# Mamba state-space stage followed by multi-head attention over image feature maps

A Trainium2 kernel in Tile, and a series of changes to it. Each change is traced through the code, then its result is given.

The first stage cuts each image into tiles of 512 columns. For each tile `front` does the normalisation, convolution and projections, `step` the state scan, and `back` the output projection and MLP. Their work is collected as tasks in a `Plan`, which records dependencies per buffer part; `order` simulates the engines to fix an issue order, and `issue` emits it. A `Ring` such as `r_yn` stands for one tag of a pool: `room` admits a new buffer only in its turn (unless the ring is `free`) and only once the buffer `bufs` places back in `given` has no tasks left. Tile adds the semaphores and gives out the real slots, and three startup tiles (`w_dt32`, `pick32`, `perm`) borrow the `yn` tag before the planned tiles use it.

## The inputs

The reference program's inputs, by name, type and shape:

~~~text
x: float32 [2, 256, 64, 64]
L0_conv_gamma: float32 [256]
L0_conv_beta: float32 [256]
L0_conv_W_in: float32 [1024, 256]
L0_conv_conv_w: float32 [512, 1, 4]
L0_conv_conv_b: float32 [512]
L0_conv_W_xp: float32 [48, 512]
L0_conv_W_dt: float32 [512, 16]
L0_conv_b_dt: float32 [512]
L0_conv_A_log: float32 [512, 16]
L0_conv_D: float32 [512]
L0_conv_W_out: float32 [256, 512]
L0_conv_W1: float32 [1024, 256]
L0_conv_b1: float32 [1024]
L0_conv_W2: float32 [256, 1024]
L0_conv_b2: float32 [256]
L1_conv_qkv_w: float32 [768, 256]
L1_conv_qkv_b: float32 [768]
~~~

## The kernel

This version passes the check below. Parts that the changes do not touch are left out, as marked.

~~~python
import heapq
import itertools
import math
from contextlib import ExitStack
import concourse.bass as bass
import concourse.tile as tile
from concourse import mybir
from concourse._compat import with_exitstack
from concourse.masks import make_identity
F32 = mybir.dt.float32
F32R = mybir.dt.float32r
AF = mybir.ActivationFunctionType
ALU = mybir.AluOpType
AX = mybir.AxisListType
PSUM = bass.MemoryType.PSUM
DRAM = bass.MemoryType.DRAM
P = 128
T = 512
GROUP = 8
HEADS = 8
D = 32
QUAD = 4
KG = HEADS * D // P
EPS = 1e-5
def group_norm_scales(nc, small, psum, tag, stats, gmat, eps_t):
    out = []
    for k in range(stats.shape[1]):
        mv = small.tile([P, 2], F32, name="gn_mv")
        nc.vector.bn_aggr(mv, stats[:, k, :, :].rearrange("p a s -> p (a s)"))
        ps = psum.tile([P, T], F32, name="gn_mean_ps", tag=tag)
        nc.tensor.matmul(ps[:, 0:1], lhsT=gmat, rhs=mv[:, 0:1], start=True, stop=True)
        sc = small.tile([P, 2], F32, name="gn_sc", bufs=4)
        nc.vector.tensor_copy(sc[:, 0:1], ps[:, 0:1])
        d = small.tile([P, 1], F32, name="gn_d")
        nc.vector.tensor_sub(d, mv[:, 0:1], sc[:, 0:1])
        e = small.tile([P, 1], F32, name="gn_e")
        nc.vector.scalar_tensor_tensor(e, d, d, mv[:, 1:2], ALU.mult, ALU.add)
        ps2 = psum.tile([P, T], F32, name="gn_var_ps", tag=tag)
        nc.tensor.matmul(ps2[:, 0:1], lhsT=gmat, rhs=e, start=True, stop=True)
        sd = small.tile([P, 1], F32, name="gn_sd")
        nc.scalar.activation(sd, ps2[:, 0:1], AF.Sqrt, bias=eps_t)
        nc.vector.reciprocal(sc[:, 1:2], sd)
        out.append(sc)
    return out
class Slots:
    def __init__(self):
        self.now = 0
        self.waiting = []
    def start(self, slot, gen):
        self.waiting.append([slot, gen])
    def run(self):
        for entry in list(self.waiting):
            if entry[0] <= self.now:
                try:
                    entry[0] = self.now + (next(entry[1]) or 1)
                except StopIteration:
                    self.waiting.remove(entry)
        self.now += 1
class Ring:
    def __init__(self, pool, shape, name, bufs, dtype=F32, free=False):
        self.make = lambda: pool.tile(shape, dtype, name=name, tag=name, bufs=bufs)
        self.bufs, self.free = bufs, free
        self.asked = 0
        self.given = []
class Buf:
    def __init__(self, ring=None, parts=1, tile=None):
        self.ring, self.parts, self.tile = ring, parts, tile
        self.left, self.free, self.given = 0, 0.0, False
    def __getitem__(self, part):
        return (self, part)
class Plan:
    HANDOVER = 0.2
    TABLE = 1.3
    TABLES = {"exp": "natural_log_exp_and_others", "gelu": "gelu_and_others", "silu": "silu_and_others"}
    class Task:
        pass
    def __init__(self, nc):
        self.nc = nc
        self.tasks = []
        self.writer, self.readers = {}, {}
    @staticmethod
    def keys(items):
        for item in items:
            if isinstance(item, Buf):
                for part in range(item.parts):
                    yield item, part
            else:
                yield item
    def add(self, engine, due, cost, emit, reads=(), writes=(), tables=(), lands=0.0):
        if engine == "SP" and due < 32:
            cost = min(cost, 0.8)
        task = Plan.Task()
        task.engine, task.due, task.cost, task.emit = engine, due, cost, emit
        task.tables, task.lands, task.at = tables, lands, len(self.tasks)
        deps = set()
        reads, writes = list(self.keys(reads)), list(self.keys(writes))
        for key in reads:
            deps.add(self.writer.get(key))
        for key in writes:
            deps.add(self.writer.get(key))
            deps.update(self.readers.get(key, ()))
        for key in reads:
            self.readers.setdefault(key, []).append(task)
        for key in writes:
            self.writer[key], self.readers[key] = task, []
        deps -= {None, task}
        task.deps, task.behind = len(deps), []
        task.ready, task.start = 0.0, None
        for dep in deps:
            dep.behind.append(task)
        task.bufs = list({id(b): b for b, _ in reads + writes}.values())
        for buf in task.bufs:
            if buf.ring and not buf.left:
                buf.turn = buf.ring.asked
                buf.ring.asked += 1
            buf.left += 1
        self.tasks.append(task)
    def room(self, task, now):
        for buf in task.bufs:
            ring = buf.ring
            if not ring or buf.given:
                continue
            if not ring.free and len(ring.given) < buf.turn:
                return False
            if len(ring.given) >= ring.bufs:
                old = ring.given[-ring.bufs]
                if old.left or old.free > now:
                    return False
        return True
    def order(self):
        waiting = {}
        for task in self.tasks:
            waiting.setdefault(task.engine, [])
            if not task.deps:
                waiting[task.engine].append(task)
        free = dict.fromkeys(waiting, 0.0)
        times, now = [0.0], 0.0
# ... lines 138 to 141 left out
        while len(out) < len(self.tasks):
# ... lines 143 to 145 left out
            for engine, tasks in waiting.items():
# ... lines 147 to 151 left out
                for task in tasks:
                    if task.ready <= now and task.due <= dues[oldest].due + HORIZON:
                        rank = (task.due + (SWITCH if task.tables and table not in task.tables else 0), task.at)
                        if (best is None or rank < best[0]) and self.room(task, now):
                            best = rank, task
# ... lines 157 to 159 left out
                tasks.remove(task)
                out.append(task)
                task.table = None
                end = now + task.cost
# ... lines 164 to 167 left out
                free[engine] = end
                done = end + task.lands
                heapq.heappush(times, end)
                heapq.heappush(times, now)
                task.new = [buf for buf in task.bufs if buf.ring and not buf.given]
                for buf in task.new:
                    buf.ring.given.append(buf)
                    buf.given = True
                for buf in task.bufs:
                    buf.left -= 1
# ... lines 178 to 180 left out
                for other in task.behind:
                    other.deps -= 1
                    other.ready = max(other.ready, done + (0 if other.engine == engine else self.HANDOVER))
                    if not other.deps:
                        waiting[other.engine].append(other)
                        heapq.heappush(times, other.ready)
        return out
    def issue(self):
        for task in self.order():
            if task.table:
                self.nc.scalar.preload_act_table_set(self.TABLES[task.table])
            for buf in task.new:
                buf.tile = buf.ring.make()
            task.emit()
SWITCH = 6
HORIZON = 24
QKV = 16
@with_exitstack
def mamba_stage(ctx, tc, xs, stats_out, consts, w, outs, scratch):
    nc = tc.nc
    ident, gmat, lnmat, eps_t = consts
    IMAGES = len(xs)
    C, L = xs[0].shape
    KC = C // P
    NT = L // T
    DI = w["conv_w"].shape[0]
    KD = DI // P
    R = w["W_dtT"].shape[0]
    NP = w["W_xpT"].shape[1]
    N = (NP - R) // 2
    HID = w["W1T"].shape[1]
    KH = HID // P
    TAPS = w["conv_w"].shape[2]
    HALO = TAPS - 1
    NQ = N // QUAD
    PQ = P // QUAD
    LOW = 64
    NS = LOW + NP
    wp = ctx.enter_context(tc.tile_pool(name="l0w", bufs=1))
    sb = ctx.enter_context(tc.tile_pool(name="l0s", bufs=2))
    dr = ctx.enter_context(tc.tile_pool(name="l0d", bufs=2, space=DRAM))
    ps = ctx.enter_context(tc.tile_pool(name="l0ps", bufs=2, space=PSUM))
    def ring(name, bufs, n=1, pool=None, rows=P, dtype=F32, free=False):
        return Ring(pool or sb, [rows, T] if n == 1 else [rows, n, T], name, bufs, dtype, free)
    mm = ring("mm", 3, pool=ps, free=True)
    r_yn, r_u, r_z = ring("yn", 3, KC), ring("u", KD + 1), ring("z", KD)
    r_xm = Ring(sb, [P, HALO + T], "xm", 3)
    r_tmp = ring("tmp", 3, free=True)
    r_lw, r_dt = ring("lw", 2), ring("dt", 2)
    r_dtr, r_dtur = ring("dt_rep", 4, 2), ring("dtu_rep", 4, 2)
    r_b, r_c = ring("b", NQ), ring("c", NQ)
    r_da0, r_da1 = ring("da0", 3), ring("da1", 2, pool=ps)
    r_bn, r_dbu1 = ring("bn", 2, pool=ps), ring("dbu1", 3)
    r_h, r_y = ring("h", 5, 2), ring("y", 1, pool=ps)
    r_proj, r_bc = ring("proj", 2), ring("bc", 1, rows=NP)
    r_hid, r_xb = ring("hid", 1, KH), ring("x_back", 1, KC)
    r_gn = Ring(sb, [P, 8], "gn", 2)
    plan = Plan(nc)
    add = plan.add
    def image_tile(x, t):
        return x.rearrange("(k p) l -> p k l", p=P)[:, :, bass.ts(t, T)]
    stats_in = [wp.tile([P, KC, NT, nc.vector.BN_STATS_DIM], F32, name=f"stats_in{b}") for b in range(IMAGES)]
    stats_bufs = [Buf(parts=KC * NT, tile=s) for s in stats_in + stats_out]
    def first(b, t, due):
        xt = Buf(r_h)
        load = lambda: nc.sync.dma_start(xt.tile, image_tile(xs[b], t))
        stats = lambda k: nc.vector.bn_stats(stats_in[b][:, k, t, :], xt.tile[:, k, :])
        if b == 0:
            xt.tile = r_h.make()
            load()
            for k in range(KC):
                stats(k)
            return
        add("SP", due, 0.8, load, [], [xt], lands=3.0)
        for k in range(KC):
            add("DVE", due, 0.7, lambda k=k: stats(k), [xt], [stats_bufs[b][k * NT + t]])
    with tc.manual_schedule():
        for t in range(NT):
            first(0, t, 0)
    def load_rows(name, src, k):
        t = wp.tile([P, k, src.shape[1]], F32, name=name)
        nc.sync.dma_start(t, src.rearrange("(k p) f -> p k f", p=P))
        return t
    def load_vec(name, src, k):
        t = wp.tile([P, k], F32, name=name)
        nc.sync.dma_start(t, src.rearrange("(k p) -> p k", p=P))
        return t
    gamma = load_vec("gamma", w["gamma"], KC)
    beta = load_vec("beta", w["beta"], KC)
    conv_w = wp.tile([P, KD, TAPS], F32, name="conv_w")
    nc.sync.dma_start(conv_w, w["conv_w"].rearrange("(k p) o t -> p k (o t)", p=P))
    conv_b = load_vec("conv_b", w["conv_b"], KD)
    w_in = load_rows("w_in", w["W_inT"], KC)
    w_xp = load_rows("w_xp", w["W_xpT"], KD)
    b_dt = load_vec("b_dt", w["b_dt"], KD)
    neg_a = wp.tile([P, KD, QUAD, NQ], F32, name="neg_a")
    nc.sync.dma_start(neg_a, w["A_log"].rearrange("p (k j q) -> p k j q", k=KD, j=QUAD))
    w_dt32 = r_yn.make()[:R, 0, :]
    nc.sync.dma_start(w_dt32, w["W_dtT"])
    pick32 = r_yn.make()[:NS, 0, :]
    nc.sync.dma_start(pick32, w["pick"])
    d_vec = load_vec("d_vec", w["D"], KD)
    perm = r_yn.make()[:, 0, 0:P]
    nc.sync.dma_start(perm, w["perm"])
    sum4 = wp.tile([P, PQ], F32, name="sum4")
    nc.sync.dma_start(sum4, w["sum4"])
    b_1 = load_vec("b_1", w["b1"], KH)
    b_2 = load_vec("b_2", w["b2"], KC)
    nc.scalar.activation(neg_a, neg_a, AF.Exp)
    nc.vector.tensor_scalar_mul(neg_a, neg_a, -1.0)
    diag_d = wp.tile([P, KD, P], F32, name="diag_d")
    for k in range(KD):
        nc.vector.tensor_scalar_mul(diag_d[:, k, :], perm, d_vec[:, k : k + 1])
    taps = wp.tile([P, KD, TAPS, P], F32, name="taps")
# ... lines 295 to 297 left out
    w_dt = wp.tile([NS, 2, DI], F32R, name="w_dt")
    nc.gpsimd.memset(w_dt.bitcast(F32), 0.0)
    pick = wp.tile([NS, NQ, P], F32R, name="pick")
# ... lines 301 to 305 left out
    projs = [wp.tile([NS, T], F32R, name=f"proj{i}") for i in range(2)]
    for t in projs:
        nc.gpsimd.memset(t.bitcast(F32), 0.0)
    r_proj.make = itertools.cycle(projs).__next__
    w_out, w_1, w_2 = (
        wp.tile([P, k, C if name != "w_1" else HID], F32, name=name)
# ... lines 312 to 314 left out
    def load_late():
        nc.sync.dma_start(b_qkv, w["qkv_b"].rearrange("(k p) -> p k", p=P))
        for tile_, name in ((w_out, "W_outT"), (w_1, "W1T"), (w_2, "W2T")):
            nc.sync.dma_start(tile_, w[name].rearrange("(k p) f -> p k f", p=P))
    state = wp.tile([P, IMAGES, KD, QUAD, NQ], F32, name="state")
    nc.vector.memset(state, 0.0)
    halo = wp.tile([P, IMAGES, KD, HALO], F32, name="halo")
    nc.vector.memset(halo, 0.0)
    state_buf = Buf(parts=IMAGES * KD * QUAD * NQ, tile=state)
    halo_buf = Buf(parts=IMAGES * KD, tile=halo)
    scales = wp.tile([P, IMAGES + 1, KC, 2], F32, name="scales")
    scales_buf = Buf(parts=(IMAGES + 1) * KC, tile=scales)
    stored = [Buf() for _ in range(IMAGES * NT)]
    b_qkv = wp.tile([P, 3 * KC], F32, name="b_qkv")
    def matmul(out, pairs):
        for i, (lhsT, rhs) in enumerate(pairs):
            nc.tensor.matmul(out, lhsT=lhsT, rhs=rhs, start=(i == 0), stop=(i == len(pairs) - 1))
# ... lines 332 to 334 left out
        out = scales_buf[b * KC + k]
        def aggregate():
            nc.vector.bn_aggr(s.tile[:, 0:2], (stats_in + stats_out)[b][:, k, :, :].rearrange("p a s -> p (a s)"))
        def spread():
            nc.vector.tensor_copy(s.tile[:, 2:3], p1.tile[:, 0:1])
            nc.vector.tensor_sub(s.tile[:, 3:4], s.tile[:, 0:1], s.tile[:, 2:3])
            nc.vector.scalar_tensor_tensor(
                s.tile[:, 4:5], s.tile[:, 3:4], s.tile[:, 3:4], s.tile[:, 1:2], ALU.mult, ALU.add
            )
        def root():
            nc.scalar.activation(s.tile[:, 5:6], p2.tile[:, 0:1], AF.Ln, bias=eps_t)
            nc.scalar.activation(scales[:, b, k, 1:2], s.tile[:, 5:6], AF.Exp, scale=-0.5)
        def shift():
            nc.vector.scalar_tensor_tensor(
                scales[:, b, k, 0:1], s.tile[:, 2:3], -1.0, scales[:, b, k, 1:2], ALU.mult, ALU.mult
            )
        add("DVE", due, 0.4, aggregate, [stats_bufs[b][k * NT + t] for t in range(NT)], [s])
        add("PE", due, 0.4, lambda: matmul(p1.tile[:, 0:1], [(gmat, s.tile[:, 0:1])]), [s], [p1])
        add("DVE", due, 0.6, spread, [p1], [s])
        add("PE", due, 0.4, lambda: matmul(p2.tile[:, 0:1], [(gmat, s.tile[:, 4:5])]), [s], [p2])
        add("ACT", due, 0.6, root, [p2], [s, out], ("exp",))
        add("DVE", due, 0.2, shift, [s], [out])
    class Tile:
        pass
    tiles = [Tile() for _ in range(IMAGES * NT)]
    STEPS = KD * NQ * 2
    def front(i):
        b, t = divmod(i, NT)
        d = tiles[i]
        due = i * STEPS
        yn = d.yn = Buf(r_yn, KC)
        def norm(k):
            y = yn.tile[:, k, :]
            nc.scalar.activation(y, y, AF.Identity, bias=scales[:, b, k, 0:1], scale=scales[:, b, k, 1:2])
        add("SP", due - 46, 1.7, lambda: nc.sync.dma_start(yn.tile, image_tile(xs[b], t)), [], [yn], lands=3.3)
        for k in range(KC):
            add("ACT", due - 41, 0.75, lambda k=k: norm(k), [yn[k], scales_buf[b * KC + k]], [yn[k]])
        mean = Buf(mm)
        add("PE", due - 40, 1.8, lambda: matmul(mean.tile, [(lnmat, yn.tile[:, k, :]) for k in range(KC)]), [yn], [mean])
        sq = [Buf(r_tmp) for _ in range(KC)]
        var = Buf(mm)
        for k in range(KC):
            def centre(k=k):
                nc.vector.tensor_sub(yn.tile[:, k, :], yn.tile[:, k, :], mean.tile)
            add("DVE", due - 39, 0.7, centre, [mean], [yn[k]])
            square = lambda k=k: nc.scalar.activation(sq[k].tile, yn.tile[:, k, :], AF.Square)
            add("ACT", due - 38, 0.65, square, [yn[k]], [sq[k], var] if k == 0 else [sq[k]])
        def rstd():
            nc.scalar.activation(var.tile, var.tile, AF.Ln, bias=eps_t)
            nc.scalar.activation(var.tile, var.tile, AF.Exp, scale=-0.5)
        add("PE", due - 37, 1.9, lambda: matmul(var.tile, [(lnmat, s.tile) for s in sq]), sq, [var])
        add("ACT", due - 36, 1.25, rstd, [], [var], ("exp",))
        for k in range(KC):
            def scale(k=k):
                y = yn.tile[:, k, :]
                nc.vector.scalar_tensor_tensor(y, y, gamma[:, k : k + 1], var.tile, ALU.mult, ALU.mult)
            def shift(k=k):
                y = yn.tile[:, k, :]
                nc.scalar.activation(y, y, AF.Identity, bias=beta[:, k : k + 1])
            add("DVE", due - 35, 0.75, scale, [var], [yn[k]])
            add("ACT", due - 34, 0.75, shift, [], [yn[k]])
        d.u = [Buf(r_u) for _ in range(KD)]
        for k in range(KD):
            conv(d, b, k, due - 33 + 4 * k)
        pp, bc = Buf(mm), Buf(r_bc)
        proj = d.proj = Buf(r_proj)
        d.bc = Buf(parts=1)
        def project():
            matmul(pp.tile[:NP, :], [(w_xp[:, k, :], d.u[k].tile) for k in range(KD)])
        def halves():
            nc.vector.tensor_sub(proj.tile[LOW:NS, :], pp.tile[:NP, :], proj.tile[:NP, :].bitcast(F32))
        def store_bc():
            d.bc.tile = dr.tile([2 * N, T], F32, name="bc_dram")
            nc.sync.dma_start(d.bc.tile, bc.tile[R:NP, :])
        add("PE", due - 14, 3.6, project, d.u, [pp, proj, bc])
        add("ACT", due - 13, 0.6, lambda: nc.scalar.copy(proj.tile[:NP, :], pp.tile[:NP, :]), [pp], [proj])
        add("ACT", due - 13, 0.6, lambda: nc.scalar.copy(bc.tile, pp.tile[:NP, :]), [pp], [bc])
        add("SP", due - 12, 0.4, store_bc, [bc], [d.bc], lands=1.6)
        add("DVE", due - 12, 0.7, halves, [pp, proj], [proj])
        d.dt, d.dtu = [None] * KD, [None] * KD
        for k in range(KD):
            softplus(d, k, due - 12 + 3 * k + (4 if k else 0))
    def conv(d, b, k, due):
        px, pc, xm = Buf(mm), Buf(mm), Buf(r_xm, 2)
        h = halo_buf[b * KD + k]
        def project():
            matmul(px.tile, [(w_in[:, c, bass.ts(k, P)], d.yn.tile[:, c, :]) for c in range(KC)])
        def convolve():
            matmul(pc.tile, [(taps[:, k, j, :], xm.tile[:, j : j + T]) for j in range(TAPS)])
        def silu():
            nc.scalar.activation(d.u[k].tile, pc.tile, AF.Silu, bias=conv_b[:, k : k + 1])
        add("PE", due, 1.8, project, [d.yn], [px, xm])
        add("POOL", due, 0.2, lambda: nc.gpsimd.tensor_copy(xm.tile[:, 0:HALO], halo[:, b, k, :]), [h], [xm[0]])
        add("ACT", due + 1, 0.6, lambda: nc.scalar.copy(xm.tile[:, HALO:], px.tile), [px], [xm[1]])
# ... lines 429 to 431 left out
    def softplus(d, k, due):
# ... lines 433 to 435 left out
        def exps():
            nc.scalar.activation(dt.tile, pd.tile, AF.Relu, bias=bias)
            nc.scalar.activation(pd.tile, pd.tile, AF.Abs, bias=bias)
            nc.scalar.activation(pd.tile, pd.tile, AF.Exp, scale=-1.0)
        def logs():
            nc.scalar.activation(lw.tile, pd.tile, AF.Ln, bias=1.0)
            nc.scalar.activation(w1.tile, pd.tile, AF.Identity, bias=1.0)
        def rest():
            nc.vector.scalar_tensor_tensor(w1.tile, w1.tile, -1.0, pd.tile, ALU.add, ALU.subtract)
        def store(buf, src, name):
            buf.tile = dr.tile([P, T], F32, name=name, bufs=2 * KD)
            nc.sync.dma_start(buf.tile, src.tile)
# ... lines 448 to 452 left out
        add("POOL", due + 3, 1.27, lambda: nc.gpsimd.tensor_add(dt.tile, dt.tile, lw.tile), [lw], [dt])
        add("SP", due + 3.5, 0.9, lambda: store(d.dt[k], dt, "dt_dram"), [dt], [d.dt[k]], lands=2.0)
        add("POOL", due + 3.5, 1.27, lambda: nc.gpsimd.tensor_mul(lw.tile, dt.tile, d.u[k].tile), [dt, d.u[k]], [lw])
        add("SP", due + 4, 0.9, lambda: store(d.dtu[k], lw, "dtu_dram"), [lw], [d.dtu[k]], lands=2.0)
    def gate(d, k, due):
        pz, z = Buf(mm), Buf(r_z)
        d.z.append(z)
        def project():
            matmul(pz.tile, [(w_in[:, c, bass.ds(DI + k * P, P)], d.yn.tile[:, c, :]) for c in range(KC)])
        add("PE", due, 1.8, project, [d.yn], [pz, z])
        add("ACT", due + 1, 0.6, lambda: nc.scalar.activation(z.tile, pz.tile, AF.Silu), [pz], [z], ("silu",))
    def back(i):
        b, t = divmod(i, NT)
        d = tiles[i]
        due = (i + 1) * STEPS + 3
        yn = d.yn
        for m in range(KC):
            po = Buf(mm)
            def project(k, po=po, m=m):
                nc.tensor.matmul(
                    po.tile, lhsT=w_out[:, k, bass.ts(m, P)], rhs=d.z[k].tile, start=(k == 0), stop=(k == KD - 1)
                )
            for k in range(0, KD, 2):
                reads = d.z if k == 0 else d.z[k : k + 2]
                add("PE", due + 2 * m, 1.9, lambda k=k, project=project: (project(k), project(k + 1)), reads, [po])
            add(
                "DVE",
                due + 2 * m + 1,
                0.7,
                lambda m=m, po=po: nc.vector.tensor_add(yn.tile[:, m, :], yn.tile[:, m, :], po.tile),
                [po],
                [yn[m]],
            )
        hid = Buf(r_hid, KH)
        xt = Buf(r_xb, KC)
        add("SP", due + 6, 1.7, lambda: nc.sync.dma_start(xt.tile, image_tile(xs[b], t)), [], [xt], lands=3.3)
        for f in range(KH):
            ph = Buf(mm)
            def up(f=f, ph=ph):
                matmul(ph.tile, [(w_1[:, c, bass.ts(f, P)], yn.tile[:, c, :]) for c in range(KC)])
            def gelu(f=f, ph=ph):
                nc.scalar.activation(hid.tile[:, f, :], ph.tile, AF.Gelu, bias=b_1[:, f : f + 1])
            add("PE", due + 5 + 1.5 * f, 1.9, up, [yn], [ph, hid if f == 0 else hid[f]])
            add("ACT", due + 6 + 1.5 * f, 0.7, gelu, [ph], [hid[f]], ("gelu",))
        for m in range(KC):
            acc = Buf(mm)
            def down(f, acc=acc, m=m):
                if f == 0:
                    nc.tensor.matmul(acc.tile, lhsT=ident, rhs=yn.tile[:, m, :], start=True, stop=False)
                for f in (f, f + 1):
                    nc.tensor.matmul(
                        acc.tile, lhsT=w_2[:, f, bass.ts(m, P)], rhs=hid.tile[:, f, :], start=False, stop=(f == KH - 1)
                    )
            for f in range(0, KH, 2):
                reads = [hid, yn[m]] if f == 0 else [hid[f], hid[f + 1]]
                add("PE", due + 19 + 4 * m + f / 2, 2.7 if f == 0 else 1.8, lambda f=f, down=down: down(f), reads, [acc])
            def end(m=m, acc=acc):
                x = xt.tile[:, m, :]
                nc.vector.scalar_tensor_tensor(x, acc.tile, b_2[:, m : m + 1], x, ALU.add, ALU.add)
                nc.vector.bn_stats(stats_out[b][:, m, t, :], x)
            add("DVE", due + 24 + 4 * m, 1.45, end, [acc], [xt[m], stats_bufs[IMAGES + b][m * NT + t]])
        store = lambda: nc.sync.dma_start(image_tile(outs[b], t), xt.tile)
        add("SP", due + 29, 1.7, store, [xt], [stored[b * NT + t]], lands=3.3)
    def qkv(b, t, due):
        hid = Buf(r_hid, KH)
        halves = [hid[5], hid[6]]
        def flat(a, n):
            return hid.tile[:, a : a + n, :].rearrange("p a t -> p (a t)")
        def weights(c, at, n):
            return flat(0, 3)[:, c * 3 * C + at : c * 3 * C + at + n]
        def load_weights(c):
            nc.sync.dma_start(weights(c, 0, 3 * C), w["qkv_wT"][c * P : (c + 1) * P, :])
        def load():
            nc.sync.dma_start(hid.tile[:, 3:5, :], image_tile(outs[b], t))
        def norm(k):
            x = hid.tile[:, 3 + k, :]
            sc = scales[:, IMAGES + b, k, :]
            nc.scalar.activation(x, x, AF.Identity, bias=sc[:, 0:1], scale=sc[:, 1:2])
        add("SP", due, 1.7, load, [stored[b * NT + t]], [hid], lands=3.3)
        for c in range(KC):
            w_parts = [hid[0]] if c == 0 else [hid[1], hid[2]]
            add("SP", due + 1 + c, 1.3, lambda c=c: load_weights(c), [], w_parts, lands=3.0)
        for k in range(KC):
            add("ACT", due + 2, 0.75, lambda k=k: norm(k), [hid[3 + k], scales_buf[(IMAGES + b) * KC + k]], [hid[3 + k]])
        for n, (i, m) in enumerate(((1, 0), (1, 1), (0, 0), (0, 1))):
            pm = Buf(mm)
            def project(i=i, m=m, pm=pm):
                matmul(pm.tile, [(weights(c, i * C + m * P, P), hid.tile[:, 3 + c, :]) for c in range(KC)])
            def high(i=i, m=m, pm=pm):
                bias = b_qkv[:, i * KC + m : i * KC + m + 1]
                nc.scalar.activation(hid.tile[:, 5, :].bitcast(F32R), pm.tile, AF.Identity, bias=bias)
            def low(i=i, m=m, pm=pm):
                bias = b_qkv[:, i * KC + m : i * KC + m + 1]
                nc.vector.scalar_tensor_tensor(
                    hid.tile[:, 6, :].bitcast(F32R), pm.tile, bias, hid.tile[:, 5, :], ALU.add, ALU.subtract
                )
            def store(i=i, m=m):
                nc.sync.dma_start(
                    scratch.qk[b * KG + m, i, t].rearrange("s c h t -> (c h) s t"), hid.tile[:, 5:7, :]
                )
# ... lines 553 to 555 left out
            add("DVE", at + 1, 0.7, low, [pm, hid[5]], [hid[6]])
            add("SP", at + 1.5, 1.7, store, halves, [], lands=3.3)
        for j in range(0, T // P, 2):
            pv = Buf(mm)
            def project(j=j, pv=pv):
                for n in range(2):
                    rows = bass.ts(j + n, P)
                    matmul(pv.tile[:, bass.ts(n, C)], [(hid.tile[:, 3 + c, rows], weights(c, 2 * C, C)) for c in range(KC)])
            def store(j=j):
                for g in range(KG):
                    cs = t * (T // P) + j
                    nc.sync.dma_start(
                        scratch.v[b * KG + g, :, cs : cs + 2, :],
                        hid.tile[:, 7, :].rearrange("p (n g c) -> p g n c", n=2, g=KG)[:, g],
                    )
            at = due + 4 + 2.2 * j
            add("PE", at, 1.8, project, [hid[k] for k in range(5)], [pv, hid[7]])
            add("ACT", at + 0.5, 0.7, lambda pv=pv: nc.scalar.copy(hid.tile[:, 7, :], pv.tile), [pv], [hid[7]])
            add("SP", at + 1, 1.0, store, [hid[7]], [], lands=2.5)
    class Step:
        pass
    steps = {}
    def where(g):
        i, r = divmod(g, STEPS)
        k, r = divmod(r, NQ * 2)
        return i, k, r // 2, r % 2 * 2
    def pooled(g):
        return g % 4 != 3
    def load_rep(g, name, src, ring_):
        i, k, _, quarter = where(g)
        rep = Buf(ring_, 2)
        def load():
            rows = src.tile.rearrange("(c j) t -> c (j t)", j=QUAD)[:, quarter * T : (quarter + 2) * T]
            nc.sync.dma_start(rep.tile, rows.unsqueeze(1).to_broadcast([PQ, QUAD, 2 * T]))
        add("SP", g - 7, 1.7, load, [src], [rep], lands=3.3)
        return rep
    def load_row(g, ring_, at):
        i, _, qd, _ = where(g)
        row = Buf(ring_)
        def load():
            src = tiles[i].bc.tile[at + qd * QUAD : at + (qd + 1) * QUAD, :]
            nc.sync.dma_start(row.tile, src.partition_broadcast(PQ))
        add("SP", g - 5, 0.9, load, [tiles[i].bc], [row], lands=3.0)
        return row
    def step(g):
# ... lines 601 to 607 left out
        if k == 0 and quarter == 0:
            d.b.append(load_row(g, r_b, 0))
            d.c.append(load_row(g, r_c, N))
        dt, dtu, rows_b, rows_c = d.dt_rep[quarter], d.dtu_rep[quarter], d.b[qd], d.c[qd]
        states = [((b * KD + k) * QUAD + quarter + j) * NQ + qd for j in range(2)]
# ... lines 613 to 615 left out
        def decay(j):
            scale = neg_a[:, k, quarter + j, qd : qd + 1]
            nc.scalar.activation(da[j].tile, dt.tile[:, j, :], AF.Exp, scale=scale)
        def broadcast_b():
            matmul(bn.tile, [(pick[:, qd, :], d.proj.tile)])
        def times_b(engine, out, j, rows):
            engine.tensor_mul(out.tile, dtu.tile[:, j, :], rows.tile)
        def scan(j):
            dbu = dbu1 if j else bn
            initial = state[:, b, k, quarter + j, qd : qd + 1]
            nc.vector.tensor_tensor_scan(h.tile[:, j, :], da[j].tile, dbu.tile, initial, ALU.mult, ALU.add)
        def keep():
            nc.scalar.copy(state[:, b, k, quarter : quarter + 2, qd : qd + 1], h.tile[:, :, T - 1 : T])
        def times_c():
            nc.gpsimd.tensor_tensor(h.tile, h.tile, rows_c.tile.unsqueeze(1).to_broadcast([P, 2, T]), ALU.mult)
# ... lines 631 to 633 left out
        if pooled(g):
            add("POOL", g - 6, 1.27, lambda: times_b(nc.gpsimd, dbu1, 1, rows_b), [dtu[1], rows_b], [dbu1])
        else:
            add("DVE", g, 0.7, lambda: times_b(nc.vector, dbu1, 1, bn), [dtu[1], bn], [dbu1])
        add("DVE", g, 0.7, lambda: times_b(nc.vector, bn, 0, bn), [dtu[0]], [bn])
# ... lines 639 to 648 left out
        def add_up():
            if qd == 0:
                nc.tensor.matmul(y.tile, lhsT=diag_d[:, k, :], rhs=d.u[k].tile, start=True, stop=False)
            for j in range(QUAD):
                nc.tensor.matmul(
                    y.tile[j * PQ : (j + 1) * PQ, :],
                    lhsT=sum4,
                    rhs=pair[j // 2].h.tile[:, j % 2, :],
                    start=False,
                    stop=(qd == NQ - 1),
                )
# ... lines 660 to 687 left out
class Scratch:
    def __init__(self, pool, groups, L):
        self.qk = pool.tile([groups, 2, L // T, 2, D, 4, T], F32, name="qk_dram")
        self.v = pool.tile([groups, P, L // P, P], F32, name="v_dram")
        self.x = pool.tile([groups, P, L], F32, name="x_dram")
    def image(self, b):
        return self.x[b * KG : (b + 1) * KG].rearrange("g c t -> (g c) t")
def load_stack(nc, dst, src, which):
    src = src.rearrange("s c h t -> s c (h t)")
    dst = dst.rearrange("p h t -> p (h t)").bitcast(F32)
    for i in range(2):
        if which:
            nc.sync.dma_start(dst[2 * i * D : 2 * (i + 1) * D, :], src.rearrange("s c x -> (s c) x"))
        else:
            for j in range(2):
                nc.sync.dma_start(dst[(2 * i + j) * D : (2 * i + j + 1) * D, :], src[i])
@with_exitstack
def attention_block(ctx, tc, b, stats, consts, w, out, scratch, range_t, prepared):
    nc = tc.nc
    ident, gmat, _, eps_t = consts
    C, L = out.shape
    KC = C // P
    NT = L // T
    NC = L // P
    SCALE = 1.0 / math.sqrt(D)
    x = scratch.image(b)
    wp = ctx.enter_context(tc.tile_pool(name=f"l1w{b}", bufs=1))
    ps_s = ctx.enter_context(tc.tile_pool(name=f"l1pss{b}", bufs=3, space=PSUM))
    ps_2 = ctx.enter_context(tc.tile_pool(name=f"l1ps2{b}", bufs=1, space=PSUM))
    ps_o = ctx.enter_context(tc.tile_pool(name=f"l1pso{b}", bufs=1, space=PSUM))
    b_qkv = wp.tile([P, 3 * KC], F32, name="b_qkv")
    nc.sync.dma_start(b_qkv, w["qkv_b"].rearrange("(k p) -> p k", p=P))
    ones = wp.tile([P, D], F32, name="ones")
    nc.gpsimd.memset(ones, 1.0)
    v = wp.tile([P, NC, C], F32, name="v")
    p2 = ctx.enter_context(tc.tile_pool(name=f"l1p2{b}", bufs=2))
    kp = ctx.enter_context(tc.tile_pool(name=f"l1k{b}", bufs=NT))
    ep = ctx.enter_context(tc.tile_pool(name=f"l1e{b}", bufs=5))
    ec = ctx.enter_context(tc.tile_pool(name=f"l1c{b}", bufs=2))
    keys = {}
    queries = {}
    def load_keys(g, t):
        k = keys[g, t] = (kq if g and t == 0 else kp).tile([P, 4, T], F32R, name="k")
        load_stack(nc, k, scratch.qk[b * KG + g, 1, t], 1)
    def load_queries(i):
        if i < KG * NT:
            g, t = divmod(i, NT)
            q = queries[i] = p2.tile([P, 4, T], F32R, name="q")
            load_stack(nc, q, scratch.qk[b * KG + g, 0, t], 0)
    def s_tile():
        return ps_s.tile([P, 2, T], F32, name="s", tag="s")
    def prepare():
        with tc.tile_pool(name=f"l1p{b}", bufs=2) as pp:
            w_qkv = pp.tile([P, KC, 3 * C], F32, name="w_qkv", bufs=1)
# ... lines 742 to 744 left out
            def load_x(t):
                if t < NT:
                    xn[t] = pp.tile([P, KC, T], F32, name="xn")
                    nc.sync.dma_start(xn[t], x.rearrange("(k p) l -> p k l", p=P)[:, :, bass.ts(t, T)])
            def normalise(t):
                for c in range(KC):
                    nc.vector.tensor_scalar(
                        xn[t][:, c, :], xn[t][:, c, :], gn[c][:, 0:1], gn[c][:, 1:2], ALU.subtract, ALU.mult
                    )
            def project(t, i):
# ... lines 755 to 764 left out
                halves = pp.tile([P, 2, KC, T], F32R, name="halves")
# ... lines 766 to 803 left out
    def load_prepared():
        def load_values(g, t):
            cs = bass.ts(t, T // P)
            nc.sync.dma_start(v[:, cs, g * P : (g + 1) * P], scratch.v[b * KG + g, :, cs, :])
        with tc.manual_schedule():
            load_queries(0)
            for t in range(NT):
                load_keys(0, t)
                load_values(0, t)
            for g in range(1, KG):
                for t in range(NT):
                    load_values(g, t)
    load_prepared() if prepared else prepare()
    p1 = ctx.enter_context(tc.tile_pool(name=f"l1p1{b}", bufs=1))
    p3 = ctx.enter_context(tc.tile_pool(name=f"l1p3{b}", bufs=2))
    kq = ctx.enter_context(tc.tile_pool(name=f"l1kq{b}", bufs=1))
    class Slot:
        pass
    S = KG * NT * NC
    SHARED = [c for c in range(8, NC) if c % 8 in (0, 2, 4, 5, 6)]
# ... lines 824 to 841 left out
    def exponentials(s, half):
        if half == 0 and s % NC < NC - 1:
            k = place(s % NC)
            first = s % NC == 0 or k == 1 and s % NC > 1
            todo[s].chunk = (todo.pop("chunk", None) or chunk()) if first else todo[s - 1].chunk
            e = todo[s].chunk[:, k // 2, :, :, k % 2]
        else:
            e = ep.tile([P, 2, T], F32, name="e")
        nc.scalar.activation(e, todo[s].s[half], AF.Exp, scale=SCALE)
        todo[s].e.append(e)
    def place(c):
        return c if c < 4 else 1 + (c - 4) % 3
    def chunk():
        return ec.tile([P, 2, 2, T, 2], F32, name="chunk")
    def sum_chunk(s, out):
        terms = todo[s].chunk.rearrange("p q h t k -> p (h t) q k")
        nc.vector.tensor_reduce(out, terms, AX.XY, ALU.add)
    def values(s):
        i, c = divmod(s, NC)
        g = i // NT
        if c == 0:
            tiles[i].po = ps_o.tile([P, T], F32, name="po")
# ... lines 864 to 871 left out
    def add_up(s):
# ... lines 873 to 875 left out
        if c == NC - 2:
            tile_.acc = p1.tile([P, 3, T], F32, name="acc_sb")
# ... lines 878 to 881 left out
        if c == 0:
            tile_.acc_p = p3.tile([P, 2, T], F32, name="acc_p")
# ... lines 884 to 888 left out
        elif c in SHARED:
            if c == SHARED[0]:
                tile_.acc_2 = ps_2.tile([P, T], F32, name="acc_2", tag="a2")
# ... lines 892 to 897 left out
    def finish(i):
# ... lines 899 to 901 left out
        po = p1.tile([P, T], F32, name="po_sb")
# ... lines 903 to 906 left out
        res = p3.tile([P, T], F32, name="res")
        nc.sync.dma_start(res, x[g * P : (g + 1) * P, cols])
        yield 3
        ps = ps_2.tile([P, T], F32, name="sums_ps", tag="a2")
# ... lines 911 to 914 left out
        sums = p1.tile([P, T], F32, name="sums")
# ... lines 916 to 920 left out
        r = p1.tile([P, T], F32, name="r")
# ... lines 922 to 957 left out
def out_of_range(ctx, tc, range_t):
    nc = tc.nc
    pool = ctx.enter_context(tc.tile_pool(name="range", bufs=1))
    ps = ctx.enter_context(tc.tile_pool(name="range_ps", bufs=1, space=PSUM))
    all_rows = pool.tile([P, 1], F32, name="all_rows")
    nc.vector.memset(all_rows, 1.0)
    top = pool.tile([P, 2], F32, name="range_top")
    nc.vector.tensor_reduce(top, range_t, AX.X, ALU.max)
    bad = pool.tile([P, 2], F32, name="range_bad")
    nc.vector.tensor_scalar(bad, top, 1e25, None, ALU.is_gt)
    count = ps.tile([1, 2], F32, name="range_count")
    nc.tensor.matmul(count, lhsT=all_rows, rhs=bad, start=True, stop=True)
    flag = pool.tile([1, 1], F32, name="range_flag")
    nc.vector.tensor_reduce(flag, count, AX.X, ALU.max)
    nc.vector.tensor_scalar_min(flag, flag, 1.0)
    flag_i = pool.tile([1, 1], mybir.dt.int32, name="range_flag_i")
# ... lines 974 to 976 left out
def attention_any_range(ctx, tc, consts, w, out, scratch):
# ... lines 978 to 980 left out
    B, C, _ = out.shape
    NT = L // T
    NC = L // P
    SCALE = 1.0 / math.sqrt(D)
    out = out.rearrange("b (g c) t -> (b g) c t", c=P)
    p1 = ctx.enter_context(tc.tile_pool(name="g1", bufs=1))
    p2 = ctx.enter_context(tc.tile_pool(name="g2", bufs=2))
    ps = ctx.enter_context(tc.tile_pool(name="gps", bufs=2, space=PSUM))
    bv = p1.tile([P, B, KG], F32, name="g_bv")
    for b in range(B):
        nc.sync.dma_start(bv[:, b, :], w["qkv_b"][2 * C : 3 * C].rearrange("(g c) -> c g", c=P))
    ones = p1.tile([P, D], F32, name="g_ones")
    nc.vector.memset(ones, 1.0)
    with tc.For_i(0, groups, 1) as g:
        k = p1.tile([P, NT, 4, T], F32R, name="g_k")
        for t in range(NT):
            load_stack(nc, k[:, t], scratch.qk[bass.ds(g, 1), 1, t].rearrange("o s c h t -> (o s) c h t"), 1)
        v = p1.tile([P, NC, P], F32, name="g_v")
        nc.sync.dma_start(v, scratch.v[bass.ds(g, 1)].rearrange("o p s c -> (o p) s c"))
        bias = p1.tile([P, 1], F32, name="g_bias")
        nc.vector.tensor_copy(bias, bv.rearrange("p b g -> p (b g)")[:, bass.ds(g, 1)])
        with tc.For_i(0, NT, 1) as t:
            q = p1.tile([P, 4, T], F32R, name="g_q")
            load_stack(nc, q, scratch.qk[bass.ds(g, 1), 0, bass.ds(t, 1)].rearrange("o n s c h t -> (o n s) c h t"), 0)
            o = p1.tile([P, T], F32, name="g_o")
            x = p1.tile([P, T], F32, name="g_x")
            nc.sync.dma_start(x, scratch.x[bass.ds(g, 1), :, bass.ds(t * T, T)].rearrange("o c t -> (o c) t"))
            for h in range(4):
                def logits(c):
                    s = ps.tile([P, T], F32, name="g_s")
                    nc.tensor.matmul(s, lhsT=k[:, c * P // T, h, c * P % T : c * P % T + P], rhs=q[:, h, :], start=True, stop=True)
                    return s
                top = p1.tile([P, T], F32, name="g_top")
# ... lines 1014 to 1016 left out
                high = ps.tile([P, T], F32, name="g_high")
                for i in range(T // P):
                    tr = ps.tile([P, P], F32, name="g_tr")
                    nc.tensor.transpose(tr, top[:, bass.ts(i, P)], ident)
                    col = p2.tile([P, 1], F32, name="g_col")
                    nc.vector.tensor_reduce(col, tr, AX.X, ALU.max)
                    wide = p2.tile([P, P], F32, name="g_wide")
# ... lines 1024 to 1026 left out
                po = ps.tile([2 * D, T], F32, name="g_po", bufs=1)
                for c in range(NC):
                    e = p2.tile([P, T], F32, name="g_e")
# ... lines 1030 to 1035 left out
                r = p2.tile([D, T], F32, name="g_r")
# ... lines 1037 to 1041 left out
def conv_preact_kernel(ctx: ExitStack, tc: tile.TileContext, x: bass.AP, w: dict, out: bass.AP):
    nc = tc.nc
    B, C, L = x.shape
    KC = C // P
    NT = L // T
    const = ctx.enter_context(tc.tile_pool(name="const", bufs=1))
    ident = const.tile([P, P], F32, name="ident")
    make_identity(nc, ident)
    gmat = const.tile([P, P], F32, name="gmat")
    nc.sync.dma_start(gmat, w["group_mean"])
    lnmat = const.tile([P, P], F32, name="lnmat")
    nc.vector.memset(lnmat, 1.0 / C)
    eps_t = const.tile([P, 1], F32, name="eps_t")
    nc.vector.memset(eps_t, EPS)
    consts = (ident, gmat, lnmat, eps_t)
    scratch = Scratch(ctx.enter_context(tc.tile_pool(name="scratch", bufs=1, space=DRAM)), B * KG, L)
    range_t = const.tile([P, 2, B * KG * NT], F32, name="range_t")
    stats1 = [const.tile([P, KC, NT, nc.vector.BN_STATS_DIM], F32, name=f"stats1{b}") for b in range(B)]
# ... lines 1060 to 1065 left out
def kernel(**inputs):
# ... lines 1067 to 1070 left out
    B, C, H, W = given["x"].shape
# ... lines 1072 to 1098 left out
    aps = {
        n: nc.dram_tensor(f"in_{n}", a.shape, mybir.dt.from_np(a.dtype), kind="ExternalInput").ap()
        for n, a in arrays.items()
    }
    out = nc.dram_tensor("out", (B, C, H * W), F32, kind="ExternalOutput").ap()
# ... lines 1104 to 1108 left out
~~~

## The check

Each version is built for the chip and then run in the instruction-level simulator with its race detector on. The run must end, and the outputs must be finite and agree with the reference within bounds. A version can fail by a data race (a PSUM bank conflict among them), a semaphore race, a deadlock, NaN or inf, wrong values, a read of memory that it has not written, or a refusal by the build. The simulator fills memory that was never written with NaN and refuses most reads of bytes that still belong to an earlier tile. Tile gives a tile its slot at its first write; tiles of one tag take their slots in the order in which the code first writes them, while other ready work may be reordered; a deadlock over slots is found when the kernel is built.

## Change 1, to the kernel above

~~~diff
--- before.py
+++ after.py
@@ -257,6 +257,10 @@
     with tc.manual_schedule():
         for t in range(NT):
             first(0, t, 0)
+        first_yn = Buf(r_yn, KC)
+        first_yn.tile, first_yn.given = r_yn.make(), True
+        r_yn.given.append(first_yn)
+        nc.sync.dma_start(first_yn.tile, image_tile(xs[0], 0))
     def load_rows(name, src, k):
         t = wp.tile([P, k, src.shape[1]], F32, name=name)
         nc.sync.dma_start(t, src.rearrange("(k p) f -> p k f", p=P))
@@ -362,11 +366,12 @@
         b, t = divmod(i, NT)
         d = tiles[i]
         due = i * STEPS
-        yn = d.yn = Buf(r_yn, KC)
+        yn = d.yn = Buf(r_yn, KC) if i else first_yn
         def norm(k):
             y = yn.tile[:, k, :]
             nc.scalar.activation(y, y, AF.Identity, bias=scales[:, b, k, 0:1], scale=scales[:, b, k, 1:2])
-        add("SP", due - 46, 1.7, lambda: nc.sync.dma_start(yn.tile, image_tile(xs[b], t)), [], [yn], lands=3.3)
+        if i:
+            add("SP", due - 46, 1.7, lambda: nc.sync.dma_start(yn.tile, image_tile(xs[b], t)), [], [yn], lands=3.3)
         for k in range(KC):
             add("ACT", due - 41, 0.75, lambda k=k: norm(k), [yn[k], scales_buf[b * KC + k]], [yn[k]])
         mean = Buf(mm)
~~~

The change allocates tile 0's `yn` buffer and issues its load beside the startup image loads, enters it in `r_yn.given`, and has `front(0)` use it without a planned load. Two things are to be checked: whether `perm`, now the fourth tile of tag `yn`, gets a slot without waiting on the release of `first_yn`, and whether the turns in `r_yn` match the order of `given`.

Tag `yn` has three slots (`ring("yn", 3, KC)`), and the startup now writes four of its tiles: `first_yn`, `w_dt32`, `pick32`, `perm`. `w_dt32` and `pick32` are staging tiles, each filled by its own DMA from `w`; the planned matmul reads `pick[:, qd, :]`, a tile of `wp`. Neither fill needs `perm` or `first_yn`, and no printed line ties the later setup uses to either. Tile may place other ready work ahead of a write that waits for a slot, so the setup uses of these two proceed while the DMA into `perm` waits, and `perm` takes a slot that one of them gives back. `first_yn` keeps its own.

In `front(0)` the first task on `first_yn` is `norm`; `left` is 0, so `add` sets turn 0 and `asked` becomes 1. `given` already holds `first_yn` at index 0. Since its `given` is True, `room` skips it and `task.new` leaves its tile alone. Tile 1 has turn 1 against a length of 1, and tile 3 finds `first_yn` at `given[-3]` and waits for its `left` to reach 0. `norm` reads what the startup DMA wrote, a dependency that Tile tracks.

Verdict: it passes the check.

Result: the version passed the check.

## Change 2, to the kernel above

~~~diff
--- before.py
+++ after.py
@@ -366,7 +366,8 @@
         def norm(k):
             y = yn.tile[:, k, :]
             nc.scalar.activation(y, y, AF.Identity, bias=scales[:, b, k, 0:1], scale=scales[:, b, k, 1:2])
-        add("SP", due - 46, 1.7, lambda: nc.sync.dma_start(yn.tile, image_tile(xs[b], t)), [], [yn], lands=3.3)
+        if i:
+            add("SP", due - 46, 1.7, lambda: nc.sync.dma_start(yn.tile, image_tile(xs[b], t)), [], [yn], lands=3.3)
         for k in range(KC):
             add("ACT", due - 41, 0.75, lambda k=k: norm(k), [yn[k], scales_buf[b * KC + k]], [yn[k]])
         mean = Buf(mm)
~~~

The change plans the SP load of `yn` from `xs[b]` only for tiles after the first, leaving the other tasks of `front` as they are. Two things are to be checked: whether `r_yn` gives tile 0's buffer in its turn when an ACT `norm` task is the first to touch it, and whether `yn.tile` for tile 0 has been written before `norm` reads it.

For tile 0, `yn` is `Buf(r_yn, KC)`, and its first task is now the ACT `norm`. `add` finds `left` at 0 and sets turn 0. In `room`, `len(ring.given)` is 0, which is neither below the turn nor at 3, so the buffer is admitted. It lands in `task.new`, and `issue` runs `buf.tile = buf.ring.make()` before `task.emit()`. The ring does its part whichever engine comes first.

The tile from `make()` carries no data. `norm` is `nc.scalar.activation(y, y, AF.Identity, ...)`, which reads and writes `yn.tile[:, k, :]` in place. With the load under `if i:`, `self.writer` has no entry for `yn[k]`, so `norm` depends only on `scales_buf`. Its own write is the tile's first and brings the slot. Tag `yn` has three slots, and `w_dt32`, `pick32` and `perm` have already used all three, so tile 0's `yn`, the fourth tile, sits on bytes of an earlier one. The first `norm` reads those bytes before anything has replaced them, and that read is refused. A chip would normalise leftover bytes in place of `image_tile(xs[0], 0)`.

Verdict: it reads memory that it has not written, or goes out of bounds.

Result: the version read memory that it had not written, or went out of bounds.

~~~text
RuntimeError: Attempt to read data for sbuf tensor yn_238 (id: 58) accessed memory that's potentially conflicting with
  - yn_141 (line 61, id: 31)
~~~

## Change 3, on top of change 1

~~~diff
--- before.py
+++ after.py
@@ -370,8 +370,7 @@
         def norm(k):
             y = yn.tile[:, k, :]
             nc.scalar.activation(y, y, AF.Identity, bias=scales[:, b, k, 0:1], scale=scales[:, b, k, 1:2])
-        if i:
-            add("SP", due - 46, 1.7, lambda: nc.sync.dma_start(yn.tile, image_tile(xs[b], t)), [], [yn], lands=3.3)
+        add("SP", due - 46, 1.7, lambda: nc.sync.dma_start(yn.tile, image_tile(xs[b], t)), [], [yn], lands=3.3)
         for k in range(KC):
             add("ACT", due - 41, 0.75, lambda k=k: norm(k), [yn[k], scales_buf[b * KC + k]], [yn[k]])
         mean = Buf(mm)
~~~

The change removes the `if i` guard, so the planned SP load runs for every tile, including tile 0, whose `first_yn` is also loaded at startup. Two things are to be checked: whether both writes of `first_yn.tile` are ordered ahead of the in-place `norm`, and whether `order` and `issue` keep the tile already given to `first_yn` when the load is its first task.

For `i` = 0, `b` and `t` are both 0, so the planned load copies `image_tile(xs[0], 0)` into `first_yn.tile`, the bytes that the startup DMA already writes. No task reads `first_yn` between the two. The Trainium skill's DMA page says that one queue does not order two DMAs and that only the completion semaphore does; Tile records the write after write and inserts that wait. The load is added with `[yn]` as writes, which `keys` expands to all `KC` parts, so each `norm` on `yn[k]` has the load as its planned writer and is emitted after it. Tile's read-after-write tracking makes `norm` wait until the data have landed. No copy can land on top of normalised values.

In `add`, the load is the first task on `first_yn`: `left` is 0, the turn is 0, and `asked` becomes 1, matching the one entry in `given`. In `room`, `buf.given` is True and the loop continues. `task.new` takes only buffers with `not buf.given`, so `issue` does not call `make()`, and the lambda writes the startup tile. The second load repeats the first with equal data.

Verdict: it passes the check.

Result: the version passed the check.
